# A change to a kernel

A Trainium2 kernel in raw Bass. Each change is traced through the code before it is run; then its result is given, and at the end why.

## The inputs

From the reference program:

~~~python
kernel_name = 'mk_perceiver_d1_seqx_r2_2ac3cc'
~~~

The reference program's inputs, by name, type and shape:

~~~text
x: float32 [8, 64, 512]
ctx_1024: float32 [8, 512, 512]
L0_xattn_Wq: float32 [512, 512]
L0_xattn_bq: float32 [512]
L0_xattn_Wk: float32 [512, 512]
L0_xattn_bk: float32 [512]
L0_xattn_Wv: float32 [512, 512]
L0_xattn_bv: float32 [512]
L0_xattn_Wo: float32 [512, 512]
L0_xattn_bo: float32 [512]
L0_attn_w_qkv: float32 [512, 1536]
L0_attn_proj_matrix: float32 [16, 32, 128]
L0_attn_w_out: float32 [512, 512]
L0_attn_b_out: float32 [512]
L0_ffn_gate_w: float32 [16, 512]
L0_ffn_Wg: float32 [16, 1024, 512]
L0_ffn_Wu: float32 [16, 1024, 512]
L0_ffn_Wd: float32 [16, 512, 1024]
L0_ffn_Ws_g: float32 [1024, 512]
L0_ffn_Ws_u: float32 [1024, 512]
L0_ffn_Ws_d: float32 [512, 1024]
~~~

## The kernel

This version passes the check below. Parts that the changes do not touch are left out, as marked.

~~~python
from contextlib import ExitStack
import numpy as np
import concourse.bass as bass
from concourse import mybir
F32 = mybir.dt.float32
F32R = mybir.dt.float32r
U32 = mybir.dt.uint32
ALU = mybir.AluOpType
ACT = mybir.ActivationFunctionType
AX = mybir.AxisListType
P = 128
B, L, S, D = 8, 64, 512, 512
H, HD, FEAT = 16, 32, 128
E, CAP, FF = 16, 8, 1024
TOK = B * L
NT = TOK // P
KT = D // P
NS = S // P
NF = FF // P
HPT = P // HD
PAIRS = H // 2
SLOTS = B * CAP
KVW = 48
LGW = 96
EPS = 1e-5
BANK = 512
def perceiver_block(nc, x_d, ctx_d, wq_d, bq_d, wk_d, bk_d, wv_d, bv_d, wo_d, bo_d, wqkv_d, proj_d,
                    wout_d, bout_d, gate_d, wg_d, wu_d, wd_d, wsg_d, wsu_d, wsd_d, out_d):
    main = ExitStack()
    with main:
        def sb(stack, name, shape, dt=F32):
            return stack.enter_context(nc.sbuf_tensor(name, shape, dt))
        def sem(name):
            return main.enter_context(nc.semaphore(name))
        x = sb(main, "x", [P, NT, D])
        xn_T = sb(main, "xn_T", [P, KT, TOK])
# ... lines 37 to 39 left out
        bias_q = sb(main, "bias_q", [P, KT])
        bias_k = sb(main, "bias_k", [P, KT])
# ... lines 42 to 47 left out
        newton = sb(main, "newton", [P, NT])
        early = ExitStack()
        w_qkv = sb(early, "w_qkv", [P, KT, 3 * D])
        w_o = sb(early, "w_o", [P, KT, D])
        cross = ExitStack()
        bo_rows = sb(cross, "bo_rows", [P, D])
        q_T = sb(cross, "q_T", [P, KT, TOK])
        wk_hi = sb(cross, "wk_hi", [P, KT, D], F32R)
        wk_lo = sb(cross, "wk_lo", [P, KT, D], F32R)
        wv_hi = sb(cross, "wv_hi", [P, KT, D], F32R)
        wv_lo = sb(cross, "wv_lo", [P, KT, D], F32R)
        ctx_raw = sb(cross, "ctx_raw", [P, KT, S])
        ctx_hi = sb(cross, "ctx_hi", [P, 2, KT, S], F32R)
        ctx_lo = sb(cross, "ctx_lo", [P, 2, KT, S], F32R)
        k_T = sb(cross, "k_T", [P, 2, KT, S])
        v_s = sb(cross, "v_s", [P, 2, NS, D])
        probs = sb(cross, "probs", [P, PAIRS, S])
        probs_T = sb(cross, "probs_T", [P, 2, 2, NS, P])
        q_diag = sb(cross, "q_diag", [P, KT, 2, P])
        o_T = sb(cross, "o_T", [P, KT, TOK])
        neg_max = sb(cross, "neg_max", [P, PAIRS])
        row_sum = sb(cross, "row_sum", [P, PAIRS])
        row_inv = sb(cross, "row_inv", [P, PAIRS])
        cross.close()
        xn_cross = probs
        linear = ExitStack()
        kl_T = sb(linear, "kl_T", [P, KT, TOK])
        k_feat = sb(linear, "k_feat", [P, 2, NT, HPT * FEAT])
        v_bd = sb(linear, "v_bd", [P, NT, H, 2, KVW])
        w_out = sb(linear, "w_out", [P, KT, D])
        ql_T = sb(linear, "ql_T", [P, KT, TOK])
# ... lines 79 to 133 left out
        ps = main.enter_context(nc.psum_tensor("ps", [P, 8, BANK], F32))
        def bank(n):
            return ps[:, n, :]
        x_in, wq_in, wv_in, bias_in = (sem(f"{n}_in") for n in ("x", "wq", "wv", "bias"))
        wk_in = [sem(f"wk_in{dt}") for dt in range(KT)]
# ... lines 139 to 143 left out
        consts = sem("consts")
        chain = sem("dve_chain")
        stats_done, std_done, xn_done = sem("stats_done"), sem("std_done"), sem("xn_done")
        xnT_ps, xnT_act, xnT_dve = sem("xnT_ps"), sem("xnT_act"), sem("xnT_dve")
        w_hi, w_split = sem("w_hi"), sem("w_split")
        ctx_hi_done, ctx_split = sem("ctx_hi_done"), sem("ctx_split")
        k_ps, k_done, v_ps, v_done = sem("k_ps"), sem("k_done"), sem("v_ps"), sem("v_done")
        q_ps, q_done, diag_done = sem("q_ps"), sem("q_done"), sem("diag_done")
        score_ps, max_done, exp_done, inv_done, prob_done = (
            sem("score_ps"), sem("max_done"), sem("exp_done"), sem("inv_done"), sem("prob_done"))
        pT_ps = sem("pT_ps")
        pT_done = [sem("pT_done_act"), sem("pT_done_dve")]
        o_ps, o_done = sem("o_ps"), sem("o_done")
        xbias_done, res_ps, x_done = sem("xbias_done"), sem("res_ps"), sem("x_done")
# ... lines 158 to 176 left out
        PROJ, TRANS, AV, SCORE = (0, 1), (2, 3), 4, (5, 6, 7)
        LN_BANK, RES_BANK = (2, 4, 0), (0, 4)
        LIN_ORDER = [("k", 0), ("k", 1), ("kv", 0), ("k", 2), ("kv", 1), ("k", 3), ("kv", 2),
                     ("q", 0), ("kv", 3), ("q", 1), ("q", 2), ("att", 0, (0, 1)), ("q", 3),
                     ("att", 0, (2, 3)), ("att", 1, (0, 1, 2, 3))]
        QKV_BY = [("act",), ("dve",)] * 2 + [("act", "dve")] * 4 + [("act",), ("dve",)] * 2
        QUARTER = FF // 4
        SHARED = [("s", t, q * QUARTER, QUARTER) for t in range(NT) for q in range(4)]
        ITEMS, REST = SHARED[:2], SHARED[2:]
# ... lines 186 to 189 left out
        AT = {item: n for n, item in enumerate(ITEMS)}
        LAST = len(ITEMS) - 1
        Y_BANK = [n for n in range(8) if n not in (2 * (LAST % 2), 2 * (LAST % 2) + 1, 4 + LAST % 2, 6 + LAST % 2)]
        def eo_rows(e):
            halves = slice(0, SLOTS), slice(SLOTS, P)
            return halves[e % 2], halves[1 - e % 2]
        def width(n):
            return ITEMS[n][3] if ITEMS[n][0] == "s" else BANK
        def shared_before(n):
            return sum(item[0] == "s" for item in ITEMS[:n])
        def qkv_count(n, who):
            return sum(who in by for by in QKV_BY[:n + 1])
        block = main.enter_context(nc.Block())
        @block.sync
        def _(sp):
            for dt in range(KT):
                sp.dma_start(k_T[:, 0, dt], wk_d[:, dt]).then_inc(wk_in[dt], 16)
                sp.dma_start(ctx_raw[:, dt], ctx_d[0, :, dt]).then_inc(ctx0_in[dt], 16)
            for tile, src in ((bias_k, bk_d), (bias_q, bq_d), (bias_v, bv_d)):
                sp.dma_start(tile[:], src).then_inc(bias_in, 16)
            sp.dma_start(x[:], x_d.rearrange("(t p) d -> p t d", p=P)).then_inc(x_in, 16)
            sp.dma_start(o_T[:], wq_d).then_inc(wq_in, 16)
            sp.dma_start(k_T[:, 1], wv_d).then_inc(wv_in, 16)
            sp.dma_start(bo_rows[:], bo_d.partition_broadcast(P)).then_inc(rows_in, 16)
            with sp.Fori(1, B) as b:
                sp.wait_ge(ctx_split, b + KT - 1)
                sp.dma_start(ctx_raw[:], ctx_d[b]).then_inc(ctx_in, 16)
            sp.dma_start(w_o[:], wo_d).then_inc(wo_in, 16)
            sp.dma_start(w_qkv[:], wqkv_d).then_inc(wqkv_in, 16)
            sp.wait_ge(x_done, NT)
            sp.dma_start(bout_rows[:], bout_d.partition_broadcast(P)).then_inc(rows_in, 16)
            sp.wait_ge(vbd_zero, 2)
            for hh in range(HPT):
                rows = slice(HD * hh, HD * (hh + 1))
                sp.dma_start(proj[rows, :, hh, :], proj_d[:, rows, :].rearrange("t p f -> p t f")).then_inc(proj_in, 16)
            sp.dma_start(w_out[:], wout_d).then_inc(wout_in, 16)
            sp.wait_ge(qkv_ps, 12)
            sp.wait_ge(xbias_done, 2 * NT)
            sp.dma_start(gate[:], gate_d).then_inc(gate_in, 16)
            sp.dma_start(ws_g[:], wsg_d).then_inc(wsg_in, 16)
            sp.dma_start(ws_u[:], wsu_d).then_inc(wsu_in, 16)
            sp.wait_ge(kv_ps, NT * KT)
            sp.dma_start(w_u0[:], wu_d[0]).then_inc(wu_in[0], 16)
            sp.dma_start(w_d0[:], wd_d[0]).then_inc(wd_in[0], 16)
            sp.dma_start(ws_d[:], wsd_d).then_inc(wsd_in, 16)
            sp.wait_ge(att_done, 2 * NT)
            sp.dma_start(w_g0[:], wg_d[0]).then_inc(wg_in[0], 16)
            for e in range(1, E):
                buf = e % 2
                if e == 2:
                    sp.wait_ge(x_done, 2 * NT)
                if e >= 2:
                    sp.wait_ge(g_ps, AT["e", e - 2] + 1)
                sp.dma_start(w_g[buf][:], wg_d[e]).then_inc(wg_in[buf], 16)
                if e >= 2:
                    sp.wait_ge(u_ps, AT["e", e - 2] + 1)
                sp.dma_start(w_u[buf][:], wu_d[e]).then_inc(wu_in[buf], 16)
                if e >= 2:
                    sp.wait_ge(down_ps, AT["e", e - 2] + 1)
                sp.dma_start(w_d[buf][:], wd_d[e]).then_inc(wd_in[buf], 16)
            for t in range(NT):
                sp.wait_ge(y_done, t + 1)
                sp.dma_start(out_d[P * t:P * (t + 1), :], x[:, t, :]).then_inc(out_sent, 16)
            sp.wait_ge(out_sent, 16 * NT)
        @block.gpsimd
        def _(pool):
            pool.memset(ident[:], 0.0).then_inc(consts, 1)
            pool.memset(ones[:], 1.0).then_inc(consts, 1)
            pool.memset(q_diag[:], 0.0).then_inc(consts, 1)
            pool.iota(iota_p[:], [[0, 1]], base=0, channel_multiplier=1,
                      allow_small_or_imprecise_dtypes=True).then_inc(consts, 1)
            pool.wait_ge(consts, 4)
            pool.affine_select(out=ident[:], in_=ident[:], compare_op=ALU.not_equal, fill=1.0, base=0,
                               pattern=[[-1, P]], channel_multiplier=1).then_inc(consts, 1)
            def build_diag(b):
                for hh in range(HPT):
                    rows = slice(HD * hh, HD * (hh + 1))
                    cols = slice(L * (hh % 2), L * (hh % 2 + 1))
                    pool.tensor_copy(q_diag[rows, :, hh // 2, cols],
                                     q_T[rows, :, bass.ds(b * L, L)]).then_inc(diag_done, 1)
            def add_row_bias(i, row_bias):
                pool.wait_ge(xn_done, NT * (i + 1))
                for t in range(NT):
                    pool.tensor_tensor(x[:, t, :], x[:, t, :], row_bias[:], ALU.add).then_inc(xbias_done, 1)
            pool.wait_ge(q_done, KT)
            build_diag(0)
            pool.wait_ge(rows_in, 16)
            pool.wait_ge(diag_done, HPT)
            add_row_bias(0, bo_rows)
            pool.wait_ge(xbias_done, NT)
            with pool.Fori(1, B) as b:
                pool.wait_ge(score_ps, b * PAIRS)
                build_diag(b)
            pool.wait_ge(x_done, NT)
            pool.memset(proj[:], 0.0).then_inc(vbd_zero, 1)
            pool.memset(v_bd[:], 0.0).then_inc(vbd_zero, 1)
            pool.wait_ge(vbd_zero, 2)
            for par in range(2):
                rows = slice(L * par, L * (par + 1))
                pool.memset(v_bd[rows, :, :, par, HD:HD + 1], 1.0).then_inc(vbd_zero, 1)
            pool.wait_ge(vbd_zero, 4)
            pool.wait_ge(rows_in, 32)
            add_row_bias(1, bout_rows)
            pool.wait_ge(x_done, 2 * NT)
            pool.memset(spread_i[:], 0.0).then_inc(consts, 1)
            pool.memset(spread_w[:], 0.0).then_inc(consts, 1)
            pool.wait_ge(logit_ps, 1)
            pool.memset(eo[:], 0.0).then_inc(consts, 1)
        @block.scalar
        def _(act):
            def ln_std(k, tiles=range(NT)):
                for t in tiles:
                    act.wait_ge(stats_done, NT * k + t + 1)
                    act.activation(std[:, t:t + 1], var_eps[:, t:t + 1], ACT.Sqrt).then_inc(std_done, 1)
            def ln_copy(k):
                for dt in (0, 2):
                    act.wait_ge(xnT_ps, KT * k + dt + 1)
                    act.copy(xn_T[:, dt, :], bank(LN_BANK[k] + dt)).then_inc(xnT_act, 1)
            def ctx_high(b, par):
                act.wait_ge(ctx_in, b * 16)
                act.copy(ctx_hi[:, par], ctx_raw[:]).then_inc(ctx_hi_done, 1)
            def first_high():
                for dt in range(KT):
                    act.wait_ge(wk_in[dt], 16)
                    act.copy(wk_hi[:, dt], k_T[:, 0, dt]).then_inc(w_hi, 1)
                    act.wait_ge(ctx0_in[dt], 16)
                    act.copy(ctx_hi[:, 0, dt], ctx_raw[:, dt]).then_inc(ctx_hi_done, 1)
            def v_out(b, par, st):
                act.wait_ge(v_ps, b * NS + st + 1)
                act.copy(v_s[:, par, st, :], bank(PROJ[st % 2])).then_inc(v_done, 1)
            def first_k_out(ht):
                act.wait_ge(k_ps, ht + 1)
                act.activation(k_T[:, 0, ht, :], bank(PROJ[ht % 2]), ACT.Identity, bias=bias_k[:, ht:ht + 1],
                               scale=1.0).then_inc(k_done, 1)
            def probs_T_out(b):
                for ht in range(KT):
                    act.wait_ge(pT_ps, b * PAIRS + 2 * ht + 1)
                    act.copy(probs_T[:, ht % 2, 0].rearrange("p s c -> p (s c)"), bank(TRANS[0])).then_inc(pT_done[0], 1)
            def values_and_exponents(b, par):
                for p in range(PAIRS):
                    if p % 2 == 0:
                        v_out(b, par, p // 2)
                    act.wait_ge(max_done, b * PAIRS + p + 1)
                    act.activation(probs[:, p, :], bank(SCORE[p % 3]), ACT.Exp, bias=neg_max[:, p:p + 1], scale=1.0,
                                   accum_out=row_sum[:, p:p + 1]).then_inc(exp_done, 1)
            first_high()
            act.wait_ge(bias_in, 48)
            act.wait_ge(w_split, KT)
            first_k_out(0)
            ln_std(0, (0, 1))
            first_k_out(1)
            ln_std(0, (2, 3))
            first_k_out(2)
            first_k_out(3)
            act.wait_ge(wv_in, 16)
            act.copy(wv_hi[:], k_T[:, 1]).then_inc(w_hi, 1)
            ln_copy(0)
            ctx_high(1, 1)
            values_and_exponents(0, 0)
            def step(b, par, more=True):
                if more:
                    ctx_high(b + 1, 1 - par)
                probs_T_out(b - 1)
                values_and_exponents(b, par)
            with act.Fori(1, B - 1, 2) as b:
                step(b, 1)
                step(b + 1, 0)
            step(B - 1, 1, more=False)
            probs_T_out(B - 1)
            ln_std(1)
            ln_copy(1)
            for n in range(12):
# ... lines 362 to 364 left out
                if n < 4:
                    act.copy(kl_T[:, n, :], bank(n % 4)).then_inc(qkv_act, 1)
                elif n < 8:
                    act.wait_ge(vbd_zero, 4)
                    act.copy(v_bd[0:L, n - 4, :, 0, 0:HD],
                             ps[0:L, n % 4, :].rearrange("p (h c) -> p h c", c=HD)).then_inc(qkv_act, 1)
                else:
                    act.copy(ql_T[:, n - 8, :], bank(n % 4)).then_inc(qkv_act, 1)
            u = w = 0
            for kind, i, *tiles in LIN_ORDER:
# ... lines 375 to 396 left out
            def item_gelu(n):
                act.wait_ge(g_ps, n + 1)
                w = width(n)
                act.activation(hid[:, n % 2, 0:w], ps[:, 2 * (n % 2), 0:w], ACT.Gelu).then_inc(gelu_done, 1)
            def send(n):
                if ITEMS[n][0] == "s":
                    return
                e = ITEMS[n][1]
                act.wait_ge(eo_done, e + 1)
                for b in range(B):
                    act.dma_start(eo_slot[CAP * e:CAP * (e + 1), b, :],
                                  eo[SLOTS * (e % 2) + CAP * b:SLOTS * (e % 2) + CAP * (b + 1), :]).then_inc(eo_sent[e % 2], 16)
# ... lines 409 to 439 left out
        def _(dve):
            links = [0]
            def link(ins):
                links[0] += 1
                ins.then_inc(chain, 1)
                dve.wait_ge(chain, links[0])
            def ln_stats(t):
                link(dve.bn_stats(stats[:, t, :], x[:, t, :]))
                link(dve.bn_aggr(mean_var[:, t, :], stats[:, t, :]))
                dve.tensor_scalar(var_eps[:, t:t + 1], mean_var[:, t, 1:2], EPS, None, ALU.add).then_inc(stats_done, 1)
            def ln_rows(k, t, xn):
                r, v, w = rstd[:, t:t + 1], var_eps[:, t:t + 1], newton[:, t:t + 1]
                dve.wait_ge(std_done, NT * k + t + 1)
                link(dve.reciprocal(r, std[:, t:t + 1]))
                link(dve.scalar_tensor_tensor(out=w, in0=r, scalar=r, in1=v, op0=ALU.mult, op1=ALU.mult))
                link(dve.tensor_scalar(w, w, -0.5, 1.5, ALU.mult, ALU.add))
                link(dve.tensor_tensor(r, r, w, ALU.mult))
                dve.tensor_scalar(xn[:, t, :], x[:, t, :], mean_var[:, t, 0:1], r,
                                  ALU.subtract, ALU.mult).then_inc(xn_done, 1)
            def residual_ln(k, xn):
                for t in range(NT):
                    if k:
                        dve.wait_ge(xbias_done, NT * (k - 1) + t + 1)
                        dve.wait_ge(res_ps, NT * (k - 1) + t + 1)
                        dve.tensor_tensor(x[:, t, :], bank(RES_BANK[k - 1] + t), x[:, t, :], ALU.add).then_inc(x_done, 1)
                        dve.wait_ge(x_done, NT * (k - 1) + t + 1)
                    ln_stats(t)
                    if t:
                        ln_rows(k, t - 1, xn)
                ln_rows(k, NT - 1, xn)
            def ln_copy(k):
                for dt in (1, 3):
                    dve.wait_ge(xnT_ps, KT * k + dt + 1)
                    dve.tensor_copy(xn_T[:, dt, :], bank(LN_BANK[k] + dt)).then_inc(xnT_dve, 1)
            def ctx_low(b, par):
                dve.wait_ge(ctx_hi_done, b + KT)
                dve.tensor_tensor(ctx_lo[:, par], ctx_raw[:], ctx_hi[:, par].bitcast(F32),
                                  ALU.subtract).then_inc(ctx_split, 1)
            def w_low(n, lo, raw, hi):
                dve.wait_ge(w_hi, n)
                dve.tensor_tensor(lo, raw, hi.bitcast(F32), ALU.subtract).then_inc(w_split, 1)
            def first_low():
                for dt in range(KT):
                    w_low(dt + 1, wk_lo[:, dt], k_T[:, 0, dt], wk_hi[:, dt])
                    dve.wait_ge(ctx_hi_done, dt + 1)
                    dve.tensor_tensor(ctx_lo[:, 0, dt], ctx_raw[:, dt], ctx_hi[:, 0, dt].bitcast(F32),
                                      ALU.subtract).then_inc(ctx_split, 1)
            def k_out(b, par):
                for ht in range(KT):
                    dve.wait_ge(k_ps, b * KT + ht + 1)
                    dve.tensor_scalar(k_T[:, par, ht, :], bank(PROJ[ht % 2]), bias_k[:, ht:ht + 1], None,
                                      ALU.add).then_inc(k_done, 1)
            def probs_T_out(b):
                for ht in range(KT):
                    dve.wait_ge(pT_ps, b * PAIRS + 2 * ht + 2)
                    dve.tensor_copy(probs_T[:, ht % 2, 1].rearrange("p s c -> p (s c)"), bank(TRANS[1])).then_inc(pT_done[1], 1)
            def o_out(b):
                dve.wait_ge(o_ps, b * KT + KT)
                for hh in range(HPT):
                    rows = slice(HD * hh, HD * (hh + 1))
                    cols = slice(L * (hh % 2), L * (hh % 2 + 1))
                    dve.tensor_tensor(o_T[rows, :, bass.ds(b * L, L)],
                                      bank(AV).rearrange("p (t c) -> p t c", t=KT)[rows, :, cols],
                                      bias_v[rows, :].unsqueeze(2).to_broadcast([HD, KT, L]), ALU.add).then_inc(o_done, 1)
            def normalise(b, p):
                dve.wait_ge(exp_done, b * PAIRS + p + 1)
                dve.reciprocal(row_inv[:, p:p + 1], row_sum[:, p:p + 1]).then_inc(inv_done, 1)
                dve.wait_ge(inv_done, b * PAIRS + p + 1)
                dve.tensor_scalar(probs[:, p, :], probs[:, p, :], row_inv[:, p:p + 1], None,
                                  ALU.mult).then_inc(prob_done, 1)
            def softmax(b):
                for p in range(PAIRS):
                    dve.wait_ge(score_ps, b * PAIRS + p + 1)
                    dve.tensor_reduce(neg_max[:, p:p + 1], bank(SCORE[p % 3]), AX.X, ALU.max,
                                      negate=True).then_inc(max_done, 1)
                    if p:
                        normalise(b, p - 1)
                normalise(b, PAIRS - 1)
            first_low()
            dve.wait_ge(x_in, 16)
            residual_ln(0, xn_cross)
            w_low(KT + 1, wv_lo[:], k_T[:, 1], wv_hi[:])
            ln_copy(0)
            dve.wait_ge(bias_in, 48)
            for ht in range(KT):
                dve.wait_ge(q_ps, ht + 1)
                dve.tensor_scalar(q_T[:, ht, :], bank(2 + ht), bias_q[:, ht:ht + 1], HD ** -0.5,
                                  ALU.add, ALU.mult).then_inc(q_done, 1)
            ctx_low(1, 1)
            softmax(0)
            def step(b, par, more=True):
                k_out(b, par)
                probs_T_out(b - 1)
                o_out(b - 1)
                if more:
                    ctx_low(b + 1, 1 - par)
                softmax(b)
            with dve.Fori(1, B - 1, 2) as b:
# ... lines 538 to 544 left out
            for n in range(12):
# ... lines 546 to 550 left out
                elif n < 8:
                    dve.wait_ge(vbd_zero, 4)
                    dve.tensor_copy(v_bd[L:P, n - 4, :, 1, 0:HD],
                                    ps[L:P, n % 4, :].rearrange("p (h c) -> p h c", c=HD)).then_inc(qkv_dve, 1)
                else:
                    dve.tensor_copy(ql_T[:, n - 8, :], bank(n % 4)).then_inc(qkv_dve, 1)
# ... lines 557 to 589 left out
            def over_experts(v):
                return v[:].unsqueeze(2).to_broadcast([P, NT, E])
            def item_hidden(n):
                dve.wait_ge(gelu_done, n + 1)
                dve.wait_ge(u_ps, n + 1)
                w = width(n)
                dve.tensor_tensor(hid[:, n % 2, 0:w], hid[:, n % 2, 0:w], ps[:, 2 * (n % 2) + 1, 0:w],
                                  ALU.mult).then_inc(hid_done, 1)
            def item_sum(n):
                kind, i = ITEMS[n][:2]
                if kind == "s":
                    if shared_before(n):
                        dve.wait_ge(sx_done, shared_before(n))
                    dve.wait_ge(down_ps, n + 1)
                    dve.tensor_tensor(x[:, i, :], bank(6 + n % 2), x[:, i, :], ALU.add).then_inc(sx_done, 1)
                elif n == LAST:
                    dve.wait_ge(down_ps, n + 1)
                    dve.tensor_copy(hid[64:P, n % 2, :], ps[64:P, 6 + n % 2, :]).then_inc(last_done[1], 1)
                else:
                    dve.wait_ge(half_done, i + 1)
                    mine, _ = eo_rows(i)
                    dve.tensor_tensor(eo[mine, :], ps[mine, 6 + n % 2, :], eo[mine, :], ALU.add).then_inc(eo_done, 1)
            dve.wait_ge(logit_ps, 1)
            got = ps[:, 6, 0:NT * LGW].rearrange("p (t c) -> p t c", t=NT)[:, :, 0:E]
            link(dve.tensor_reduce(lmax[:], got, AX.X, ALU.max))
            dve.tensor_tensor(logit[:], got, over_experts(lmax), ALU.subtract).then_inc(lsub_done, 1)
            dve.wait_ge(lexp_done, 1)
            link(dve.tensor_reduce(lsum[:], logit[:], AX.X, ALU.add))
            link(dve.reciprocal(linv[:], lsum[:]))
            dve.tensor_tensor(logit[:], logit[:], over_experts(linv), ALU.mult).then_inc(score_done, 1)
            dve.wait_ge(scoreT_ps, 1)
            link(dve.tensor_copy(score_T, ps[0:E, 7, :]))
# ... lines 622 to 624 left out
            for b in range(B):
                ins = dve.max_index(top_i[:, b, :], top_w[:, b, :], score_T[:, L * b:L * (b + 1)])
            link(ins)
            link(dve.tensor_copy(top_f[:], top_i[:]))
            odd = top_f[:].rearrange("e (t u) c -> e t u c", u=2)[:, :, 1, :]
            link(dve.tensor_scalar(odd, odd, float(L), None, ALU.add))
            dve.wait_ge(consts, 7)
            own = ident[0:E, 0:E].unsqueeze(2).to_broadcast([E, E, SLOTS])
            for src, dst in ((top_f, spread_i), (top_w, spread_w)):
                flat = src[:].rearrange("e b c -> e (b c)").unsqueeze(1).to_broadcast([E, E, SLOTS])
                dve.tensor_tensor(dst[0:E], flat, own, ALU.mult).then_inc(spread_done, 1)
            item_hidden(0)
            pick2 = pick[:].rearrange("p e s -> p (e s)")
            for i in range(2):
                dve.wait_ge(pick_ps, i + 1)
                cols = slice(BANK * i, BANK * (i + 1))
                dve.tensor_scalar(pick2[:, cols], bank(4 + i), iota_p[:, 0:1], None, ALU.is_equal).then_inc(pick_done, 1)
            dve.wait_ge(pick_done, 2)
            for i in range(2):
                dve.wait_ge(pick_ps, i + 3)
                half_e = slice(E // 2 * i, E // 2 * (i + 1))
                dve.tensor_tensor(pick_w[:, :, half_e, :].rearrange("p b e c -> p e b c"),
                                  pick[:, half_e, :].rearrange("p e (b c) -> p e b c", b=B),
                                  bank(6 + i).rearrange("p (e b c) -> p e b c", e=E // 2, b=B), ALU.mult).then_inc(pick_done, 1)
            dve.wait_ge(pick_done, 4)
            dve.wait_ge(consts, 8)
            for t in range(NT):
                slots = slice(2 * CAP * t, 2 * CAP * (t + 1))
                src = pick_w[:, 2 * t:2 * t + 2, E - 1, :].unsqueeze(1).to_broadcast([P, 2, 2, CAP])
                dve.tensor_copy(give_last_T[:, t, :, slots].rearrange("p h (b c) -> p h b c", c=CAP), src).then_inc(last_T_done, 1)
            item_hidden(1)
            for g in range(1, 2 * KT, 2):
# ... lines 657 to 680 left out
        def _(pe):
            def ln_transpose(k, xn):
                for t in range(NT):
                    pe.wait_ge(xn_done, NT * k + t + 1)
                    for dt in range(KT):
                        ins = pe.transpose(ps[:, LN_BANK[k] + dt, P * t:P * (t + 1)], xn[:, t, P * dt:P * (dt + 1)],
                                           ident[:])
                        if t == NT - 1:
                            ins.then_inc(xnT_ps, 1)
            def xn_T_ready(k):
                pe.wait_ge(xnT_act, 2 * (k + 1))
                pe.wait_ge(xnT_dve, 2 * (k + 1))
            def product3(dst, lhs, rhs):
                (l_hi, l_lo), (r_hi, r_lo) = lhs, rhs
                for dt in range(KT):
                    for i, (a, c) in enumerate(((l_hi, r_hi), (l_hi, r_lo), (l_lo, r_hi))):
                        ins = pe.matmul(dst, a(dt), c(dt), start=(dt == 0 and i == 0), stop=(dt == KT - 1 and i == 2))
                return ins
            def project_k(b, par, first=False):
                pe.wait_ge(ctx_split, b + KT)
                for ht in range(KT):
                    if ht >= 2:
                        pe.wait_ge(k_done, b * KT + ht - 1)
                    elif not first:
                        pe.wait_ge(v_done, b * NS + ht - 1)
                    cols = slice(P * ht, P * (ht + 1))
                    product3(bank(PROJ[ht % 2]),
                             (lambda dt: wk_hi[:, dt, cols], lambda dt: wk_lo[:, dt, cols]),
                             (lambda dt: ctx_hi[:, par, dt, :], lambda dt: ctx_lo[:, par, dt, :])).then_inc(k_ps, 1)
            def project_v(b, par, st):
                if st >= 2:
                    pe.wait_ge(v_done, b * NS + st - 1)
                else:
                    pe.wait_ge(k_done, b * KT + st + 3)
                cols = slice(P * st, P * (st + 1))
                product3(bank(PROJ[st % 2]),
                         (lambda dt: ctx_hi[:, par, dt, cols], lambda dt: ctx_lo[:, par, dt, cols]),
                         (lambda dt: wv_hi[:, dt, :], lambda dt: wv_lo[:, dt, :])).then_inc(v_ps, 1)
            def values_and_scores(b, par, first=False):
                for p in range(PAIRS):
                    if p % 2 == 0:
                        project_v(b, par, p // 2)
                        pe.wait_ge(k_done, b * KT + p // 2 + 1)
                    if p == 0:
                        pe.wait_ge(diag_done, b * HPT + HPT)
                    if not (first and p < 3):
                        pe.wait_ge(exp_done, b * PAIRS + (p - 2 if p >= 3 else (-1, 0, -2)[p]))
                    pe.matmul(bank(SCORE[p % 3]), q_diag[:, p // 2, p % 2, :], k_T[:, par, p // 2, :],
                              start=True, stop=True).then_inc(score_ps, 1)
            def probs_transpose(b, ht):
                for pr in range(2):
                    pe.wait_ge(prob_done, b * PAIRS + 2 * ht + pr + 1)
                    if ht:
                        pe.wait_ge(pT_done[pr], b * KT + ht)
                    for st in range(NS):
                        ins = pe.transpose(ps[:, TRANS[pr], P * st:P * (st + 1)],
                                           probs[:, 2 * ht + pr, P * st:P * (st + 1)], ident[:])
                    ins.then_inc(pT_ps, 1)
            def attend(b, par, ht):
                for pr in range(2):
                    pe.wait_ge(pT_done[pr], b * KT + ht + 1)
                for st in range(NS):
                    for pr in range(2):
                        cols = slice(2 * HD * (2 * ht + pr), 2 * HD * (2 * ht + pr + 1))
                        ins = pe.matmul(ps[64 * pr:64 * (pr + 1), AV, P * ht:P * (ht + 1)], v_s[:, par, st, cols],
                                        probs_T[:, ht % 2, pr, st, :], start=(st == 0), stop=(st == NS - 1),
                                        skip_group_check=True)
                ins.then_inc(o_ps, 1)
            def attention(b, par):
                pe.wait_ge(v_done, b * NS + NS)
                probs_transpose(b, 0)
                for ht in range(1, KT):
                    probs_transpose(b, ht)
                    attend(b, par, ht - 1)
                attend(b, par, KT - 1)
            pe.wait_ge(consts, 5)
            pe.wait_ge(w_split, KT)
            project_k(0, 0, first=True)
            ln_transpose(0, xn_cross)
            xn_T_ready(0)
            pe.wait_ge(wq_in, 16)
            for ht in range(KT):
                for dt in range(KT):
                    ins = pe.matmul(bank(2 + ht), o_T[:, dt, P * ht:P * (ht + 1)], xn_T[:, dt, :],
                                    start=(dt == 0), stop=(dt == KT - 1))
                ins.then_inc(q_ps, 1)
            pe.wait_ge(w_split, KT + 1)
            values_and_scores(0, 0, first=True)
            def step(b, par):
                project_k(b, par)
                attention(b - 1, 1 - par)
                values_and_scores(b, par)
# ... lines 773 to 777 left out
            def residual(k, rows_T, w):
                for t in range(NT):
                    for dt in range(KT):
                        ins = pe.matmul(bank(RES_BANK[k] + t), rows_T[:, dt, P * t:P * (t + 1)], w[:, dt, :],
                                        start=(dt == 0), stop=(dt == KT - 1))
                    ins.then_inc(res_ps, 1)
            pe.wait_ge(o_done, B * HPT)
            pe.wait_ge(wo_in, 16)
            residual(0, o_T, w_o)
# ... lines 787 to 789 left out
            def qkv_out(n):
                if "act" in QKV_BY[n]:
                    pe.wait_ge(qkv_act, qkv_count(n, "act"))
                if "dve" in QKV_BY[n]:
                    pe.wait_ge(qkv_dve, qkv_count(n, "dve"))
# ... lines 795 to 877 left out
            def item_gate(n):
                item_up(n, w_g, ws_g, 0, wg_in, wsg_in, g_ps)
            def item_value(n):
                item_up(n, w_u, ws_u, 1, wu_in, wsu_in, u_ps)
            def item_transpose(n):
                pe.wait_ge(hid_done, n + 1)
                for j in range(width(n) // P):
                    ins = pe.transpose(ps[:, 4 + n % 2, P * j:P * (j + 1)], hid[:, n % 2, P * j:P * (j + 1)], ident[:])
                ins.then_inc(hidT_ps, 1)
# ... lines 887 to 970 left out
def rows_first(w, tiles):
    return np.ascontiguousarray(w.reshape(*w.shape[:-2], tiles, P, w.shape[-1]).swapaxes(-3, -2))
def kernel(**inputs):
# ... lines 974 to 1002 left out
    args = [nc.dram_tensor(f"in_{k}", v.shape, mybir.dt.from_np(v.dtype), kind="ExternalInput").ap() for k, v in arrays.items()]
    out = nc.dram_tensor("out", (TOK, D), F32, kind="ExternalOutput").ap()
# ... lines 1005 to 1008 left out
~~~

## The check

Each version is built for the chip and then run in the instruction-level simulator with its race detector on. The run must end, and the outputs must be finite and agree with the reference within bounds. A version can fail by a data race, a semaphore race, a deadlock, NaN or inf, wrong values, a read of memory that it has not written, or a refusal by the build. The simulator fills memory that was never written with NaN and refuses most reads of bytes that still belong to an earlier tile.

## Change 1, to the kernel above

~~~diff
--- before.py
+++ after.py
@@ -51,7 +51,7 @@
         w_o = sb(early, "w_o", [P, KT, D])
         cross = ExitStack()
         bo_rows = sb(cross, "bo_rows", [P, D])
-        q_T = sb(cross, "q_T", [P, KT, TOK])
+        q_twice = sb(cross, "q_twice", [P, PAIRS, TOK])
         wk_hi = sb(cross, "wk_hi", [P, KT, D], F32R)
         wk_lo = sb(cross, "wk_lo", [P, KT, D], F32R)
         wv_hi = sb(cross, "wv_hi", [P, KT, D], F32R)
@@ -59,17 +59,20 @@
         ctx_raw = sb(cross, "ctx_raw", [P, KT, S])
         ctx_hi = sb(cross, "ctx_hi", [P, 2, KT, S], F32R)
         ctx_lo = sb(cross, "ctx_lo", [P, 2, KT, S], F32R)
-        k_T = sb(cross, "k_T", [P, 2, KT, S])
-        v_s = sb(cross, "v_s", [P, 2, NS, D])
+        k_halves = sb(cross, "k_halves", [P, KT, 2, S], F32R)
+        v_s = sb(cross, "v_s", [P, NS, D])
         probs = sb(cross, "probs", [P, PAIRS, S])
         probs_T = sb(cross, "probs_T", [P, 2, 2, NS, P])
-        q_diag = sb(cross, "q_diag", [P, KT, 2, P])
+        q_diag = sb(cross, "q_diag", [P, 2, PAIRS, P], F32R)
         o_T = sb(cross, "o_T", [P, KT, TOK])
         neg_max = sb(cross, "neg_max", [P, PAIRS])
         row_sum = sb(cross, "row_sum", [P, PAIRS])
         row_inv = sb(cross, "row_inv", [P, PAIRS])
+        head_mask = sb(cross, "head_mask", [P, 2])
+        bias_q_scaled = sb(cross, "bias_q_scaled", [P, KT])
         cross.close()
-        xn_cross = probs
+        xn_cross, wk_raw = probs[:, 0:KT], probs[:, KT:2 * KT]
+        wq_raw, wv_raw = o_T, v_s
         linear = ExitStack()
         kl_T = sb(linear, "kl_T", [P, KT, TOK])
         k_feat = sb(linear, "k_feat", [P, 2, NT, HPT * FEAT])
@@ -147,8 +150,9 @@
         xnT_ps, xnT_act, xnT_dve = sem("xnT_ps"), sem("xnT_act"), sem("xnT_dve")
         w_hi, w_split = sem("w_hi"), sem("w_split")
         ctx_hi_done, ctx_split = sem("ctx_hi_done"), sem("ctx_split")
-        k_ps, k_done, v_ps, v_done = sem("k_ps"), sem("k_done"), sem("v_ps"), sem("v_done")
-        q_ps, q_done, diag_done = sem("q_ps"), sem("q_done"), sem("diag_done")
+        k_ps, k_hi_done, k_done, v_ps, v_done = sem("k_ps"), sem("k_hi_done"), sem("k_done"), sem("v_ps"), sem("v_done")
+        q_ps, q_done, bias_scaled = sem("q_ps"), sem("q_done"), sem("bias_scaled")
+        diag_hi_done, diag_done = sem("diag_hi_done"), sem("diag_done")
         score_ps, max_done, exp_done, inv_done, prob_done = (
             sem("score_ps"), sem("max_done"), sem("exp_done"), sem("inv_done"), sem("prob_done"))
         pT_ps = sem("pT_ps")
@@ -203,13 +207,13 @@
         @block.sync
         def _(sp):
             for dt in range(KT):
-                sp.dma_start(k_T[:, 0, dt], wk_d[:, dt]).then_inc(wk_in[dt], 16)
+                sp.dma_start(wk_raw[:, dt], wk_d[:, dt]).then_inc(wk_in[dt], 16)
                 sp.dma_start(ctx_raw[:, dt], ctx_d[0, :, dt]).then_inc(ctx0_in[dt], 16)
             for tile, src in ((bias_k, bk_d), (bias_q, bq_d), (bias_v, bv_d)):
                 sp.dma_start(tile[:], src).then_inc(bias_in, 16)
             sp.dma_start(x[:], x_d.rearrange("(t p) d -> p t d", p=P)).then_inc(x_in, 16)
-            sp.dma_start(o_T[:], wq_d).then_inc(wq_in, 16)
-            sp.dma_start(k_T[:, 1], wv_d).then_inc(wv_in, 16)
+            sp.dma_start(wq_raw[:], wq_d).then_inc(wq_in, 16)
+            sp.dma_start(wv_raw[:], wv_d).then_inc(wv_in, 16)
             sp.dma_start(bo_rows[:], bo_d.partition_broadcast(P)).then_inc(rows_in, 16)
             with sp.Fori(1, B) as b:
                 sp.wait_ge(ctx_split, b + KT - 1)
@@ -255,31 +259,21 @@
         def _(pool):
             pool.memset(ident[:], 0.0).then_inc(consts, 1)
             pool.memset(ones[:], 1.0).then_inc(consts, 1)
-            pool.memset(q_diag[:], 0.0).then_inc(consts, 1)
+            pool.memset(head_mask[:], 0.0).then_inc(consts, 1)
             pool.iota(iota_p[:], [[0, 1]], base=0, channel_multiplier=1,
                       allow_small_or_imprecise_dtypes=True).then_inc(consts, 1)
             pool.wait_ge(consts, 4)
+            for hh in range(HPT):
+                pool.memset(head_mask[HD * hh:HD * (hh + 1), hh % 2:hh % 2 + 1], 1.0).then_inc(consts, 1)
+            pool.wait_ge(consts, 4 + HPT)
             pool.affine_select(out=ident[:], in_=ident[:], compare_op=ALU.not_equal, fill=1.0, base=0,
                                pattern=[[-1, P]], channel_multiplier=1).then_inc(consts, 1)
-            def build_diag(b):
-                for hh in range(HPT):
-                    rows = slice(HD * hh, HD * (hh + 1))
-                    cols = slice(L * (hh % 2), L * (hh % 2 + 1))
-                    pool.tensor_copy(q_diag[rows, :, hh // 2, cols],
-                                     q_T[rows, :, bass.ds(b * L, L)]).then_inc(diag_done, 1)
             def add_row_bias(i, row_bias):
                 pool.wait_ge(xn_done, NT * (i + 1))
                 for t in range(NT):
                     pool.tensor_tensor(x[:, t, :], x[:, t, :], row_bias[:], ALU.add).then_inc(xbias_done, 1)
-            pool.wait_ge(q_done, KT)
-            build_diag(0)
             pool.wait_ge(rows_in, 16)
-            pool.wait_ge(diag_done, HPT)
             add_row_bias(0, bo_rows)
-            pool.wait_ge(xbias_done, NT)
-            with pool.Fori(1, B) as b:
-                pool.wait_ge(score_ps, b * PAIRS)
-                build_diag(b)
             pool.wait_ge(x_done, NT)
             pool.memset(proj[:], 0.0).then_inc(vbd_zero, 1)
             pool.memset(v_bd[:], 0.0).then_inc(vbd_zero, 1)
@@ -311,16 +305,30 @@
             def first_high():
                 for dt in range(KT):
                     act.wait_ge(wk_in[dt], 16)
-                    act.copy(wk_hi[:, dt], k_T[:, 0, dt]).then_inc(w_hi, 1)
+                    act.copy(wk_hi[:, dt], wk_raw[:, dt]).then_inc(w_hi, 1)
                     act.wait_ge(ctx0_in[dt], 16)
                     act.copy(ctx_hi[:, 0, dt], ctx_raw[:, dt]).then_inc(ctx_hi_done, 1)
             def v_out(b, par, st):
                 act.wait_ge(v_ps, b * NS + st + 1)
-                act.copy(v_s[:, par, st, :], bank(PROJ[st % 2])).then_inc(v_done, 1)
-            def first_k_out(ht):
-                act.wait_ge(k_ps, ht + 1)
-                act.activation(k_T[:, 0, ht, :], bank(PROJ[ht % 2]), ACT.Identity, bias=bias_k[:, ht:ht + 1],
-                               scale=1.0).then_inc(k_done, 1)
+                act.copy(v_s[:, st, :], bank(PROJ[st % 2])).then_inc(v_done, 1)
+            def k_high(b, ht):
+                act.wait_ge(k_ps, b * KT + ht + 1)
+                for pr in range(2):
+                    rows = slice(64 * pr, 64 * (pr + 1))
+                    act.activation(k_halves[rows, ht, pr, :], ps[rows, PROJ[ht % 2], :], ACT.Identity,
+                                   bias=bias_k[rows, ht:ht + 1], scale=1.0).then_inc(k_hi_done, 1)
+            def q_out(ht):
+                act.wait_ge(q_ps, ht + 1)
+                for pr in range(2):
+                    rows = slice(64 * pr, 64 * (pr + 1))
+                    for to in range(2):
+                        ins = act.activation(q_twice[64 * to:64 * (to + 1), 2 * ht + pr, :], ps[rows, 2 + ht, :], ACT.Identity,
+                                             bias=bias_q_scaled[rows, ht:ht + 1], scale=HD ** -0.5)
+                ins.then_inc(q_done, 1)
+            def diag_high(b):
+                for i in range(2):
+                    act.activation(q_diag[:, 0, :, L * i:L * (i + 1)], q_twice[:, :, bass.ds(b * L, L)], ACT.Identity,
+                                   scale=head_mask[:, i:i + 1]).then_inc(diag_hi_done, 1)
             def probs_T_out(b):
                 for ht in range(KT):
                     act.wait_ge(pT_ps, b * PAIRS + 2 * ht + 1)
@@ -334,22 +342,31 @@
                                    accum_out=row_sum[:, p:p + 1]).then_inc(exp_done, 1)
             first_high()
             act.wait_ge(bias_in, 48)
-            act.wait_ge(w_split, KT)
-            first_k_out(0)
+            k_high(0, 0)
             ln_std(0, (0, 1))
-            first_k_out(1)
+            k_high(0, 1)
             ln_std(0, (2, 3))
-            first_k_out(2)
-            first_k_out(3)
+            k_high(0, 2)
+            k_high(0, 3)
             act.wait_ge(wv_in, 16)
-            act.copy(wv_hi[:], k_T[:, 1]).then_inc(w_hi, 1)
+            act.copy(wv_hi[:], wv_raw[:]).then_inc(w_hi, 1)
             ln_copy(0)
+            act.wait_ge(bias_scaled, 1)
+            q_out(0)
+            q_out(2)
+            act.wait_ge(q_done, KT)
+            act.wait_ge(consts, HPT + 4)
+            diag_high(0)
             ctx_high(1, 1)
             values_and_exponents(0, 0)
             def step(b, par, more=True):
+                act.wait_ge(score_ps, b * PAIRS)
+                diag_high(b)
+                for ht in range(KT):
+                    k_high(b, ht)
+                probs_T_out(b - 1)
                 if more:
                     ctx_high(b + 1, 1 - par)
-                probs_T_out(b - 1)
                 values_and_exponents(b, par)
             with act.Fori(1, B - 1, 2) as b:
                 step(b, 1)
@@ -458,11 +475,10 @@
                                   ALU.subtract, ALU.mult).then_inc(xn_done, 1)
             def residual_ln(k, xn):
                 for t in range(NT):
-                    if k:
-                        dve.wait_ge(xbias_done, NT * (k - 1) + t + 1)
-                        dve.wait_ge(res_ps, NT * (k - 1) + t + 1)
-                        dve.tensor_tensor(x[:, t, :], bank(RES_BANK[k - 1] + t), x[:, t, :], ALU.add).then_inc(x_done, 1)
-                        dve.wait_ge(x_done, NT * (k - 1) + t + 1)
+                    dve.wait_ge(xbias_done, NT * (k - 1) + t + 1)
+                    dve.wait_ge(res_ps, NT * (k - 1) + t + 1)
+                    dve.tensor_tensor(x[:, t, :], bank(RES_BANK[k - 1] + t), x[:, t, :], ALU.add).then_inc(x_done, 1)
+                    dve.wait_ge(x_done, NT * (k - 1) + t + 1)
                     ln_stats(t)
                     if t:
                         ln_rows(k, t - 1, xn)
@@ -480,15 +496,34 @@
                 dve.tensor_tensor(lo, raw, hi.bitcast(F32), ALU.subtract).then_inc(w_split, 1)
             def first_low():
                 for dt in range(KT):
-                    w_low(dt + 1, wk_lo[:, dt], k_T[:, 0, dt], wk_hi[:, dt])
+                    w_low(dt + 1, wk_lo[:, dt], wk_raw[:, dt], wk_hi[:, dt])
                     dve.wait_ge(ctx_hi_done, dt + 1)
                     dve.tensor_tensor(ctx_lo[:, 0, dt], ctx_raw[:, dt], ctx_hi[:, 0, dt].bitcast(F32),
                                       ALU.subtract).then_inc(ctx_split, 1)
-            def k_out(b, par):
-                for ht in range(KT):
-                    dve.wait_ge(k_ps, b * KT + ht + 1)
-                    dve.tensor_scalar(k_T[:, par, ht, :], bank(PROJ[ht % 2]), bias_k[:, ht:ht + 1], None,
-                                      ALU.add).then_inc(k_done, 1)
+            def k_low(b, ht):
+                for pr in range(2):
+                    rows, to = slice(64 * pr, 64 * (pr + 1)), slice(64 * (1 - pr), 64 * (2 - pr))
+                    dve.wait_ge(k_hi_done, (b * KT + ht) * 2 + pr + 1)
+                    ins = dve.scalar_tensor_tensor(out=k_halves[to, ht, pr, :], in0=ps[rows, PROJ[ht % 2], :],
+                                                   scalar=bias_k[rows, ht:ht + 1],
+                                                   in1=k_halves[rows, ht, pr, :].bitcast(F32), op0=ALU.add, op1=ALU.subtract)
+                ins.then_inc(k_done, 1)
+            def q_out(ht):
+                dve.wait_ge(q_ps, ht + 1)
+                for pr in range(2):
+                    rows = slice(64 * pr, 64 * (pr + 1))
+                    for to in range(2):
+                        ins = dve.tensor_scalar(q_twice[64 * to:64 * (to + 1), 2 * ht + pr, :], ps[rows, 2 + ht, :],
+                                                bias_q[rows, ht:ht + 1], HD ** -0.5, ALU.add, ALU.mult)
+                ins.then_inc(q_done, 1)
+            def diag_low(b):
+                for i in range(2):
+                    cols = slice(L * i, L * (i + 1))
+                    dve.wait_ge(diag_hi_done, 2 * b + i + 1)
+                    ins = dve.scalar_tensor_tensor(out=q_diag[:, 1, :, cols], in0=q_twice[:, :, bass.ds(b * L, L)],
+                                                   scalar=head_mask[:, i:i + 1], in1=q_diag[:, 0, :, cols].bitcast(F32),
+                                                   op0=ALU.mult, op1=ALU.subtract)
+                ins.then_inc(diag_done, 1)
             def probs_T_out(b):
                 for ht in range(KT):
                     dve.wait_ge(pT_ps, b * PAIRS + 2 * ht + 2)
@@ -516,19 +551,32 @@
                         normalise(b, p - 1)
                 normalise(b, PAIRS - 1)
             first_low()
+            dve.wait_ge(bias_in, 48)
+            dve.tensor_scalar(bias_q_scaled[:], bias_q[:], HD ** -0.5, None, ALU.mult).then_inc(bias_scaled, 1)
+            k_low(0, 0)
             dve.wait_ge(x_in, 16)
-            residual_ln(0, xn_cross)
-            w_low(KT + 1, wv_lo[:], k_T[:, 1], wv_hi[:])
+            ln_stats(0)
+            ln_stats(1)
+            k_low(0, 1)
+            ln_rows(0, 0, xn_cross)
+            ln_stats(2)
+            ln_stats(3)
+            k_low(0, 2)
+            ln_rows(0, 1, xn_cross)
+            k_low(0, 3)
+            ln_rows(0, 2, xn_cross)
+            ln_rows(0, 3, xn_cross)
+            w_low(KT + 1, wv_lo[:], wv_raw[:], wv_hi[:])
             ln_copy(0)
-            dve.wait_ge(bias_in, 48)
-            for ht in range(KT):
-                dve.wait_ge(q_ps, ht + 1)
-                dve.tensor_scalar(q_T[:, ht, :], bank(2 + ht), bias_q[:, ht:ht + 1], HD ** -0.5,
-                                  ALU.add, ALU.mult).then_inc(q_done, 1)
+            q_out(1)
+            q_out(3)
+            diag_low(0)
             ctx_low(1, 1)
             softmax(0)
             def step(b, par, more=True):
-                k_out(b, par)
+                diag_low(b)
+                for ht in range(KT):
+                    k_low(b, ht)
                 probs_T_out(b - 1)
                 o_out(b - 1)
                 if more:
@@ -628,7 +676,7 @@
             link(dve.tensor_copy(top_f[:], top_i[:]))
             odd = top_f[:].rearrange("e (t u) c -> e t u c", u=2)[:, :, 1, :]
             link(dve.tensor_scalar(odd, odd, float(L), None, ALU.add))
-            dve.wait_ge(consts, 7)
+            dve.wait_ge(consts, HPT + 7)
             own = ident[0:E, 0:E].unsqueeze(2).to_broadcast([E, E, SLOTS])
             for src, dst in ((top_f, spread_i), (top_w, spread_w)):
                 flat = src[:].rearrange("e b c -> e (b c)").unsqueeze(1).to_broadcast([E, E, SLOTS])
@@ -647,7 +695,7 @@
                                   pick[:, half_e, :].rearrange("p e (b c) -> p e b c", b=B),
                                   bank(6 + i).rearrange("p (e b c) -> p e b c", e=E // 2, b=B), ALU.mult).then_inc(pick_done, 1)
             dve.wait_ge(pick_done, 4)
-            dve.wait_ge(consts, 8)
+            dve.wait_ge(consts, HPT + 8)
             for t in range(NT):
                 slots = slice(2 * CAP * t, 2 * CAP * (t + 1))
                 src = pick_w[:, 2 * t:2 * t + 2, E - 1, :].unsqueeze(1).to_broadcast([P, 2, 2, CAP])
@@ -722,11 +770,13 @@
                         project_v(b, par, p // 2)
                         pe.wait_ge(k_done, b * KT + p // 2 + 1)
                     if p == 0:
-                        pe.wait_ge(diag_done, b * HPT + HPT)
+                        pe.wait_ge(diag_done, b + 1)
                     if not (first and p < 3):
                         pe.wait_ge(exp_done, b * PAIRS + (p - 2 if p >= 3 else (-1, 0, -2)[p]))
-                    pe.matmul(bank(SCORE[p % 3]), q_diag[:, p // 2, p % 2, :], k_T[:, par, p // 2, :],
-                              start=True, stop=True).then_inc(score_ps, 1)
+                    for half in range(2):
+                        ins = pe.matmul(bank(SCORE[p % 3]), q_diag[:, half, p, :], k_halves[:, p // 2, p % 2, :],
+                                        start=(half == 0), stop=(half == 1))
+                    ins.then_inc(score_ps, 1)
             def probs_transpose(b, ht):
                 for pr in range(2):
                     pe.wait_ge(prob_done, b * PAIRS + 2 * ht + pr + 1)
@@ -742,7 +792,7 @@
                 for st in range(NS):
                     for pr in range(2):
                         cols = slice(2 * HD * (2 * ht + pr), 2 * HD * (2 * ht + pr + 1))
-                        ins = pe.matmul(ps[64 * pr:64 * (pr + 1), AV, P * ht:P * (ht + 1)], v_s[:, par, st, cols],
+                        ins = pe.matmul(ps[64 * pr:64 * (pr + 1), AV, P * ht:P * (ht + 1)], v_s[:, st, cols],
                                         probs_T[:, ht % 2, pr, st, :], start=(st == 0), stop=(st == NS - 1),
                                         skip_group_check=True)
                 ins.then_inc(o_ps, 1)
@@ -753,7 +803,7 @@
                     probs_transpose(b, ht)
                     attend(b, par, ht - 1)
                 attend(b, par, KT - 1)
-            pe.wait_ge(consts, 5)
+            pe.wait_ge(consts, HPT + 5)
             pe.wait_ge(w_split, KT)
             project_k(0, 0, first=True)
             ln_transpose(0, xn_cross)
@@ -761,7 +811,7 @@
             pe.wait_ge(wq_in, 16)
             for ht in range(KT):
                 for dt in range(KT):
-                    ins = pe.matmul(bank(2 + ht), o_T[:, dt, P * ht:P * (ht + 1)], xn_T[:, dt, :],
+                    ins = pe.matmul(bank(2 + ht), wq_raw[:, dt, P * ht:P * (ht + 1)], xn_T[:, dt, :],
                                     start=(dt == 0), stop=(dt == KT - 1))
                 ins.then_inc(q_ps, 1)
             pe.wait_ge(w_split, KT + 1)
~~~

### Trace

1. Hunks in order.
 - Buffers: q_T becomes q_twice [P,8,512]. k_T becomes k_halves [P,4,2,512] in F32R, and v_s loses its second buffer. q_diag becomes [P,2,8,128] in F32R. head_mask and bias_q_scaled are new, and raw weights lie in probs, o_T and v_s.
 - Semaphores: k_hi_done, bias_scaled and diag_hi_done are added.
 - SP: DMA targets are renamed.
 - Pool: head masks are built, and build_diag and its waits go.
 - ACT: k_high, q_out and diag_high are added, and step is reordered.
 - DVE: k_low, q_out and diag_low are added, the first layer norm is unrolled, and consts waits rise by HPT.
 - PE: two F32R matmuls per score, single v_s, new counts for consts and diag_done.

2. Space: q_twice adds 8 KiB, q_diag 4 KiB, v_s gives back 8 KiB, k_halves stays at 16 KiB. The net is 4 KiB plus 24 bytes. Printed tensors total about 154 (cross) + 32 (early) + 16 (x, xn_T) = 202 KiB, plus small ones, against about 208 usable. Lines 37 to 39 and 42 to 47 are left out, so the exact total cannot be formed.

3. Raw weights: wk_raw is probs slots 4..7 and xn_cross slots 0..3, so they are disjoint. Could an Exp write probs early? It waits on `max_done`, hence on a score that PE issues after `w_split` KT+1 and after its transposes. The Trainium skill states that matmuls complete in program order. wv_raw is v_s; v_out(0,0,0) waits v_ps 1, and project_v follows `pe.wait_ge(w_split, KT + 1)`, so ACT's copy and DVE's subtraction have both read it. wq_raw is o_T, first overwritten by o_out after o_ps 4. All three are closed.

4. consts: four increments, a wait at 4, four mask memsets to 8, a wait at 8, affine_select to 9. ACT waits HPT+4 = 8, which only the eight earlier instructions can supply. PE waits 9. Spread memsets make 11 = HPT+7, eo makes 12 = HPT+8. Each mask memset starts at 0, 32, 64 or 96, after the zeroing completes. Any further consts wait in the left-out lines cannot be judged.

5. Start-up deadlock? ACT does k_high 0, std 0 and 1, k_high 1, std 2 and 3, k_high 2 and 3. DVE does k_low 0, stats 0 and 1, k_low 1, rows 0, stats 2 and 3, k_low 2, rows 1, k_low 3, rows 2 and 3. std 0 and 1 need stats 0 and 1, which follow only k_low 0. k_high 1 comes next and frees k_low 1. rows 0 needs std_done 1, already made. stats 2 and 3 then free ACT. PE ht=2 waits k_done 1, ht=3 waits k_done 2. No cycle. The removed ACT wait on w_split guarded overwriting raw weights in k_T; k_halves holds none.

6. The K halves share a bank: may DVE read rows 0..63 while ACT still reads rows 64..127? k_low(pr=0) waits k_hi_done 1, and ACT's second activation can be in flight. The skill's PSUM page says collisions are per bank × 32-partition quadrant, and accesses in different quadrants are clean. Rows 0..63 and 64..127 share none. For pr=1 the count is 2, after ACT's last read. k_done comes from the second k_low, so PE's reuse follows every reader. Middle trip b=3, ht=2: wait (14)*2+1 = 29, with 28 earlier increments, so it is exact.

7. Operand legality of k_low: in0 is PSUM, in1 SBUF, so one PSUM tensor and one SBUF tensor. The two-SBUF-input hang needs two SBUF tensors. Scalar and in1 start on the same partition; only the output moves 64 partitions. ACT and DVE q_out make the same half move. diag_low's SBUF inputs both start at partition 0. F32R output of a subtraction matches what wk_lo already uses. ACT writes the high values as F32R, so both matmul operands have rounded producers.

8. Q: ACT takes banks 2 and 4, DVE banks 3 and 5; q_done reaches 4 only when all are in. ACT waits 4 before diag_high(0). DVE's reads follow diag_hi_done, so they cover ACT's writes too. bias_q_scaled is written before bias_scaled. ACT gives q*s + b*s and DVE (q+b)*s, which agree. PE's first score in bank 5 waits diag_done 1, after all q_out reads.

9. Values: for p = 2ht+pr, k_halves[:, ht, pr] holds high rows in half pr and low rows in the other. q_twice repeats that pair's 64 q rows on both halves. The mask for i keeps rows with hh % 2 == i, in both halves. One matmul gives q_hi·(k_hi+k_lo), the second adds q_lo·(k_hi+k_lo); start on half 0 and stop on half 1 form one group. Column L*i + token keeps the former layout.

10. Single buffers in the loop. For b=1, ACT waits score_ps 8 before diag_high and k_high, so the old q_diag and k_halves reads are over; b=7 waits 56. DVE follows through diag_hi_done 2b+1, 2b+2 and k_hi_done. For v_s, could v_out(b) overwrite values attend(b-1) reads? PE's step runs attention(b-1) before project_v(b), and v_out waits v_ps b*4+1, so the reads are complete. PE waits diag_done b+1, one per b, from diag_low's last instruction on a FIFO engine.

11. Loop order: ACT now runs k_high(b) and probs_T_out(b-1) before ctx_high(b+1). PE's project_k(b) needs only ctx_split b+4, made in the previous DVE step. DVE runs k_low, probs_T_out and o_out before ctx_low(b+1), which waits for ctx_high. PE attention(b-1) needs neither. No cycle; ctx_raw reload still waits ctx_split.

12. Removed Pool waits: x bias now starts after xn_done 4, when ln_rows has finished reading x. DVE's residual waits xbias_done, and Pool's next work waits x_done 4, which implies it. residual_ln loses `if k`, and its printed k=0 call is gone. Printed reuse of cross memory on SP and Pool waits x_done 4. o_T moves 4 KiB; where the second layer norm's tile lies is left out.

13. No fault is established. The riskiest new access is v_s without its second buffer, closed by `act.wait_ge(v_ps, b * NS + st + 1)` behind PE's attention(b-1). Remaining doubt is in the left-out lines: total space, other consts waits, overlay addresses. The forecast is a pass.

Verdict before the run: it passes the check (chance of passing: 82 in 100).

### Result

The version passed the check.

## Why change 1 passed

A near version deadlocked:

~~~text
DeadlockException: Deadlock detected!
simulate(): machine quiescent with 72 timeline(s) still parked — deadlock:
  core 0 I-1110: parked on SemWait { wait: SyncWait { sync_type: semaphore, id: 141, ant_name: Some("k_hi_done"), wait_mode: sem_ge_imm, wait_value: Some(3), wait_reg: None }, receive_overhead_ns: 7 }
  core 0 I-217: parked on SemWait { wait: SyncWait { sync_type: semaphore, id: 132, ant_name: Some("xn_done"), wait_mode: sem_ge_imm, wait_value: Some(4), wait_reg: None }, receive_overhead_ns: 35 }
[cut]
~~~

From that version to this one:

~~~diff
--- before.py
+++ after.py
@@ -557,12 +557,12 @@
             dve.wait_ge(x_in, 16)
             ln_stats(0)
+            ln_stats(1)
             k_low(0, 1)
-            ln_stats(1)
             ln_rows(0, 0, xn_cross)
+            ln_stats(2)
+            ln_stats(3)
             k_low(0, 2)
-            ln_stats(2)
             ln_rows(0, 1, xn_cross)
             k_low(0, 3)
-            ln_stats(3)
             ln_rows(0, 2, xn_cross)
             ln_rows(0, 3, xn_cross)
~~~

The place where the near version broke is the start-up interleaving of ACT and DVE. ACT runs `k_high(0, 0)`, `ln_std(0, (0, 1))`, `k_high(0, 1)`, `ln_std(0, (2, 3))`, `k_high(0, 2)`. Each queue is in order, so ACT reaches `k_high(0, 1)` only after `stats_done` 2. DVE must therefore issue `ln_stats(1)` before `k_low(0, 1)`.

The near version had `k_low(0, 1)` ahead of `ln_stats(1)`. The first wait in that call is (0*4+1)*2+0+1 = 3 on `k_hi_done`, the parked wait of I-1110. `k_high(0, 0)` supplies 2. ACT then stands at `stats_done` 2 with 1 made, by the code. I-217, at `xn_done` 4, is likely Pool's `add_row_bias(0, bo_rows)`, a consequence.

The passing order makes stats 0 and 1 before `k_low(0, 1)`, and stats 2 and 3 before `k_low(0, 2)`, which needs `k_hi_done` 5. That second pair would close the same cycle if it came later (not run). The rule comes from the code's waits and the message.

Elsewhere `act.wait_ge(score_ps, b * PAIRS)` protects the single `q_diag` and `k_halves`. PE's order, attention(b-1) before project_v(b), with the `v_ps` wait, protects the single `v_s`.

On a chip. No chip run of this version is shown, and a pass in the simulator leaves that open.

The trace in hindsight. Step 5 decided it: it walked both queues and placed stats 0 and 1 before `k_low` 1, then stats 2 and 3 before `k_low` 2. That is the order the near version lacked.

Step 11 is false in "needs only ctx_split b+4": `project_k` also waits `v_done` b*4+ht-1 for ht 0 and 1, and `k_done` b*4+ht-1 for ht 2 and 3. At b=1 these are 3, 4 and 5, 6. The first come from ACT's `v_out` of batch b-1 and the others from `k_low`, so there is still no cycle.

Step 13 names `v_s` as the riskiest access; the near run broke at the start-up order instead.

The doubts left open in steps 2, 4, 12 and 13 rested on left-out lines; the pass settles them for this check.

To carry over. When work on two in-order engines is interleaved by hand, list each engine's issue order with the counts it waits for, and check that every count is produced before the other engine's matching wait.
